# A change to a kernel

A Trainium2 kernel in raw Bass. Each change is traced through the code before it is run; then its result is given, and at the end why.

## The inputs

From the reference program:

~~~python
kernel_name = 'mk_decoder_preln_d1_seqx_r4_d7d0c3'
~~~

The reference program's inputs, by name, type and shape:

~~~text
x: float32 [16, 256, 256]
ctx_1024: float32 [16, 256, 256]
L0_attn_Wq: float32 [256, 256]
L0_attn_Wk: float32 [256, 256]
L0_attn_Wv: float32 [256, 256]
L0_attn_Wo: float32 [256, 256]
L0_attn_omega: float32 [128, 64]
L0_attn_W1: float32 [256, 1024]
L0_attn_b1: float32 [1024]
L0_attn_W2: float32 [1024, 256]
L0_attn_b2: float32 [256]
L0_attn_gamma: float32 [256]
L0_attn_beta: float32 [256]
L0_xattn_edge_index: int32 [2, 16]
L0_xattn_Wq: float32 [256, 256]
L0_xattn_bq: float32 [256]
L0_xattn_Wk: float32 [256, 256]
L0_xattn_bk: float32 [256]
L0_xattn_Wv: float32 [256, 256]
L0_xattn_bv: float32 [256]
L0_ffn_Wg: float32 [16, 256]
L0_ffn_W1: float32 [16, 256, 176]
L0_ffn_W2: float32 [16, 176, 256]
L0_ffn_W3: float32 [16, 256, 176]
~~~

## The kernel

This version passes the check below. Parts that the changes do not touch are left out, as marked.

~~~python
from contextlib import ExitStack
import concourse.bass as bass
from concourse import mybir
F32 = mybir.dt.float32
F32R = mybir.dt.float32r
I32 = mybir.dt.int32
BF16 = mybir.dt.bfloat16
ALU = mybir.AluOpType
ACT = mybir.ActivationFunctionType
AX_X = mybir.AxisListType.X
P = 128
LN_EPS = 1e-5
ATTN_LN_EPS = 1e6
FEAT_EPS = 1e-6
def decoder(nc, x, ctxT, WqT, WkT, Wv, Wo, omegaT, W1, b1, W2, b2, gamma, beta,
            xWqT, xbq, xWkT, xbk, xWvT, xbv, WgT, E1, E3, E2, out):
    NSEQ, S, D = x.shape
    DC = D // P
    TS = S // P
    NT = NSEQ * TS
    DH, M = omegaT.shape
    H = D // DH
    FF = W1.shape[1]
    FC = FF // P
    NE = WgT.shape[1]
    INTER = E1.shape[2]
    IR = INTER - P
    LO = 64
    TOPK = 2
    SLOT_TILES = NT * TOPK + NE
# ... lines 31 to 37 left out
    assert SLOT_TILES <= P and SLOT_TILES % 16 == 0 and IR <= LO and LO + IR <= P
    RW = D + 16
    EXPERT_ROWS = NT * P
    ROW_TILES = NE * NT + 1
# ... lines 42 to 47 stand in the diff
    ADDING = 3
    SURE = SLOT_TILES - GB
    TILES = (NASSIGN + NE * (P - 1)) // P
    LEFT = TILES - SURE
# ... lines 52 to 54 left out
    with ExitStack() as stack:
        def sb(name, shape, dt=F32):
# ... lines 57 to 63 stand in the diff
        bet_sb = sb("bet_sb", [P, DC])
        bq_sb = sb("bq_sb", [P, DC])
# ... lines 66 to 72 left out
        before = sb("before", [P, P])
# ... lines 74 to 84 left out
        zero_rows = sb("zero_rows", [P, TS * RW])
# ... lines 86 to 106 left out
        need_i, need_s = sb("need_i", [P, NE], I32), sb("need_s", [P, NE], I32)
        total, need, cum_a, cum_b, ended, ended_need = (sb(n, [P, NE]) for n in (
            "total", "need", "cum_a", "cum_b", "ended", "ended_need"))
# ... lines 110 to 125 stand in the diff
        def pair(name, n):
# ... lines 127 to 132 stand in the diff
        qpT = sb1("qpT", [P, H, S])
# ... lines 134 to 200 stand in the diff
        fused_ps = sem("fused_ps")
        split_hi, split_lo, pool_split_lo, b1_ps, b1_ready = (sem(n) for n in (
# ... lines 203 to 221 left out
        wo_ps, y_ready = sem("wo_ps"), sem("y_ready")
        zT_ps, hT_ready = sem("zT_ps"), sem("hT_ready")
        w1_ps, relu_ready, fT_ready = sem("w1_ps"), sem("relu_ready"), sem("fT_ready")
        w2_ps, xb2_ready, x1_ready = sem("w2_ps"), sem("xb2_ready"), sem("x1_ready")
# ... lines 226 to 229 left out
        v2_ps, v2_ready, prT_ps, prT_ready = sem("v2_ps"), sem("v2_ready"), sem("prT_ps"), sem("prT_ready")
        av_ps, xbv_ready, x2_ready = sem("av_ps"), sem("xbv_ready"), sem("x2_ready")
        xn3T_ps, xn3T_ready = sem("xn3T_ps"), sem("xn3T_ready")
        logit_ps, logit_ready = sem("logit_ps"), sem("logit_ready")
# ... lines 234 to 256 stand in the diff
        def buffer_of(r):
            return max(0, r - (NSEQ - 3)) if isinstance(r, int) else 0
        def hold(eng, s, value):
            eng.wait_ge(s, value)
            eng.sem_inc(held)
# ... lines 262 to 268 stand in the diff
            turn(NSEQ + 1, None, None, NSEQ - 1, NSEQ - 2, None)
            turn(NSEQ + 2, None, None, None, NSEQ - 1, None)
        def in_groups(step, eng, begin=None):
            for u in range(GB):
# ... lines 273 to 280 left out
            for u in range(LEFT):
                step(SURE + u, u, True)
        def first(n):
# ... lines 284 to 289 stand in the diff
            def load(dst, src, s):
                sp.dma_start(dst, src).then_inc(s, 16)
            def load_x(n):
                if not first(n):
                    sp.wait_ge(x_loaded, n * 16)
                sp.dma_start(X[:, tiles_of(n), :], x_v[:, tiles_of(n), :]).then_inc(x_loaded, 16)
# ... lines 296 to 309 left out
            load(raw_xk[:, :, :], xWkT.rearrange("(c p) n -> p c n", p=P), cross_loaded)
            load(raw_xv[:, :, :], xWvT.rearrange("(c p) n -> p c n", p=P), cross_loaded)
            load(bq_sb[:, :], xbq, cross_loaded)
            load(bk_sb[:, :], xbk, cross_loaded)
# ... lines 314 to 341 stand in the diff
                    if not (isinstance(b, int) and b == NSEQ - 1):
                        sp.wait_ge(ctx_ready, b + 1)
                        sp.dma_start(ctx_raw, ctx_v[:, bass.ds(b + 1, 1), :, :]
                                     .rearrange("p b c s -> p (b c) s")).then_inc(ctx_loaded, 16)
# ... lines 346 to 353 stand in the diff
            sp.wait_ge(x2_stored, 16 * NSEQ)
            sp.wait_ge(zeroed, 16 * (NSEQ + 1))
            sp.wait_ge(plan_ready, 1)
            tiles = [tile_of(s) for s in range(3)]
            sp.wait_ge(placed, NSEQ * 16 * TOPK * TS)
# ... lines 359 to 390 left out
        def _(pool):
# ... lines 392 to 399 left out
            pool.affine_select(out=ident[:, :], in_=ones[:, :], compare_op=ALU.is_equal, fill=0.0, base=0,
                               pattern=[[-1, P]], channel_multiplier=1).then_inc(const_ready, 1)
            pool.affine_select(out=before[:, :], in_=ones[:, :], compare_op=ALU.is_gt, fill=0.0, base=0,
                               pattern=[[1, P]], channel_multiplier=-1).then_inc(const_ready, 1)
            for lo in (0, S):
                pool.affine_select(out=mask[:, lo:lo + P], in_=mask[:, lo:lo + P], compare_op=ALU.is_ge, fill=0.0,
                                   base=0, pattern=[[1, P]], channel_multiplier=-1).then_inc(const_ready, 1)
            fl = {"allow_small_or_imprecise_dtypes": True}
            pool.iota(back[:, :, :], pattern=[[0, TS], [-1, NE]], base=NE, channel_multiplier=0, **fl)\
                .then_inc(const_ready, 1)
            pool.iota(part_no[:, :], pattern=[[1, 1]], base=0, channel_multiplier=1, **fl).then_inc(const_ready, 1)
            for c in (place0[:, :], carry[:, 0, :]):
                pool.iota(c, pattern=[[NT * P, NE]], base=0, channel_multiplier=0, **fl).then_inc(const_ready, 1)
# ... lines 413 to 419 stand in the diff
                pool.tensor_copy(short[:, :], whole[:, :]).then_inc(const_ready, 1)
            pool.wait_ge(const_ready, N_CONST)
            def root(n, seq, eps):
                pool.wait_ge(mv_ready[n], seq + 1)
                pool.tensor_tensor(veps[:, n, :], mv[:, n, :, 1], eps[:, :], ALU.add).then_inc(veps_ready[n], 1)
                pool.wait_ge(veps_ready[n], seq + 1)
                pool.tensor_tensor(rstd[:, n, :], veps[:, n, :], halfneg[:, :], ALU.pow).then_inc(rstd_ready[n], 1)
            def add_bias(seq, row, after, done):
                hold(pool, after, seq + 1)
                xs = X[:, tiles_of(seq), :]
                pool.tensor_tensor(xs, xs, row[:, :].unsqueeze(1).broadcast_to([P, TS, D]), ALU.add).then_inc(done, 1)
# ... lines 431 to 461 left out
            def keep_rows(r):
                kept = (rows, rows_cross, rows_last)[buffer_of(r)]
# ... lines 464 to 473 left out
            def store_rows(r):
                kept = (rows, rows_cross, rows_last)[buffer_of(r)]
# ... lines 476 to 483 left out
            def turn(i, a, f, b, r, nxt):
# ... lines 485 to 505 left out
                last_cross = isinstance(i, int) and i == NSEQ + 1
# ... lines 507 to 536 left out
            root(0, 0, eps_ln)
            pool.wait_ge(ffn_loaded, 16 * 6)
            pool.wait_ge(cross_loaded, 16 * 7)
# ... lines 540 to 546 stand in the diff
                    .then_inc(edges_loaded, 16)
            def scatter(s, u):
                hold(pool, sidx_ready, s + 1)
                hold(pool, yg_ready, s + 1)
                hold(pool, may_add, s + 1)
                pool.indirect_dma_start(out_rows, bass.IndirectOffsetOnAxis(sidx[:, u:u + 1], 0), yg[:, u, :], None,
                                        bounds_check=NT * P - 1, oob_is_err=False, compute_op=ALU.add).then_inc(scattered[u], 16)
            in_groups(lambda s, u, last: scatter(s, u), pool)
        @block.tensor
        def _(pe):
            def mm(out_, lhsT, rhs, start=True, stop=True):
                return pe.matmul(out_, lhsT, rhs, start=start, stop=stop)
            def keep_clock(bank, n):
                for _ in range(n):
                    mm(ps[:, bank, 0:S], ident[:, :], mask[:, 0:S])
            def turn_tiles(bank, src):
                for c in range(DC):
                    for t in range(TS):
                        lo = c * S + t * P
# ... lines 566 to 585 left out
            def fuse(n):
                for c in range(DC):
                    for h in range(H):
                        lo = n * H * D + h * D + c * P
# ... lines 590 to 597 left out
            def turn_cross_weights():
                pe.wait_ge(cross_loaded, 16 * 7)
                for bank, raw in ((6, raw_xq), (7, raw_xk)):
                    for e in range(DC):
                        for c in range(DC):
                            lo = e * D + c * P
# ... lines 604 to 635 left out
            def turn(i, a, f, b, r, nxt):
                last_ffn = isinstance(i, int) and i == NSEQ
                last_cross = isinstance(i, int) and i == NSEQ + 1
# ... lines 639 to 808 left out
                if a is not None:
                    pe.wait_ge(attnT_ready, a + 1)
                    by_token(3, attnT, wo).then_inc(wo_ps, 1)
# ... lines 812 to 814 left out
            pe.wait_ge(const_ready, N_CONST)
# ... lines 816 to 818 left out
            in_turns(pe, turn)
            keep_clock(2, 9)
# ... lines 821 to 827 stand in the diff
                e = expert_at.pop(u, None)
                if e is None:
                    e = nc.values_load_multi_w_load_instructions(
                        expert_i[0:1, bass.ds(s, 1)], engines=[mybir.EngineType.PE], min_val=0, max_val=NE - 1,
# ... lines 832 to 835 left out
            def turn_rows(s, u):
                pe.wait_ge(rows_loaded[u], (s - u) * PER + 16)
                for c in range(DC):
                    last = pe.transpose(ps[:, u % 2, c * P:(c + 1) * P], xg[:, u, c * P:(c + 1) * P], ident[:, :])
# ... lines 840 to 849 stand in the diff
                for c in range(2):
                    last = pe.transpose(ps[:, 4 + u % 2, c * P:(c + 1) * P], hid[:, u % 2, c * P:(c + 1) * P],
                                        ident[:, :])
                last.then_inc(hidT_ps, 1)
            def down(s, u):
# ... lines 855 to 858 left out
                def part(hid_part, c, w, rows, start, stop):
                    return mm(ps[:, 6 + u % 2, 0:D], hidT[hid_part][0:rows, u % 2, c, :],
                              w[0:rows, bass.ds(e, 1), :].rearrange("p e d -> p (e d)"), start, stop)
                part(0, 0, e2a[0], P, True, False)
                part(0, 0, e2a[1], P, False, False)
                part(0, 1, e2b, LO + IR, False, False)
# ... lines 865 to 871 stand in the diff
            def slot_tiles(s, u, last):
                if isinstance(s, int) and s == 1:
                    pe.wait_ge(edges_loaded, 16 * 2)
                    for o in range(2):
                        last_mm = mm(ps[0:1, 1, (2 + o) * P:(3 + o) * P], edge[:, o, D:D + 1], ident[:, :])
                    last_mm.then_inc(edge_ps, 1)
                if isinstance(s, int) and s == 3:
                    pe.wait_ge(edges_read, 1)
                if not (last and u + 2 >= LEFT):
                    turn_rows(s + 2, (u + 2) % GB)
# ... lines 882 to 888 stand in the diff
            in_groups(slot_tiles, pe, expert_at.clear)
            down(TILES - 1, LEFT - 1)
        @block.scalar
        def _(act):
            def copy(out_, in_):
# ... lines 894 to 905 stand in the diff
            def split_fused(n, w):
# ... lines 907 to 909 left out
            act.wait_ge(const_ready, N_CONST)
            act.wait_ge(attn_loaded, 16 * 2)
            for w, raw in ((wv, raw_v), (wo, raw_o)):
                copy(w[0], raw[:, :, :]).then_inc(split_hi, 1)
# ... lines 914 to 926 left out
            def turn(i, a, f, b, r, nxt):
                last_ffn = isinstance(i, int) and i == NSEQ
                last_cross = isinstance(i, int) and i == NSEQ + 1
# ... lines 930 to 966 left out
                if f is not None:
                    act.wait_ge(zT_ps, f + 1)
                    copy(hT[0], bank(4)).then_inc(hT_hi, 1)
                if a is not None:
                    features(0)
                if b is not None:
                    act.wait_ge(q_ps, b + 1)
                    for c in range(DC):
                        last = act.activation(qT[0][:, c, :], bank(6)[:, c, :], ACT.Identity, bias=bg_sb[:, c:c + 1])
# ... lines 976 to 984 stand in the diff
                    act.wait_ge(cross_loaded, 16 * 7)
                    copy(xwv[0], raw_xv[:, :, :]).then_inc(split_hi, 1)
# ... lines 987 to 1024 left out
                if b is not None:
                    act.wait_ge(prT_ps, b + 1)
                    copy(prT[0], bank(7)).then_inc(prT_hi, 1)
                if last_ffn or last_cross:
                    choice_counts(r)
                if a is not None:
                    for n in range(2):
                        act.wait_ge(qpT_ps, a * 2 + (n + 1))
# ... lines 1033 to 1038 stand in the diff
                    copy_router_rows(b, 7)
                if a is not None:
                    act.wait_ge(attnT_ps, a + 1)
                    copy(attnT[0], bank(2)).then_inc(attnT_hi, 1)
                if nxt is not None:
                    copy_next(nxt)
                if first(i):
                    for n, nat in enumerate((nat_q, nat_k)):
                        act.wait_ge(cross_w_ps, n + 1)
                        copy(nat, bank(6 + n)).then_inc(cross_w_ready, 1)
                    act.wait_ge(cross_w_ps, 3)
# ... lines 1050 to 1073 stand in the diff
                    .then_inc(rows_loaded[u], 16)
            def gate_half(s, u):
                if not (isinstance(s, int) and s < 2):
                    act.wait_ge(hid_ready, s - 1)
                act.wait_ge(e13_ps, s + 1)
                act.activation(silu[:, u % 2, :], ps[:, 2 + u % 2, 0:INTER], ACT.Silu).then_inc(silu_ready, 1)
# ... lines 1080 to 1085 left out
            def rows_out(s, u):
                if not (isinstance(s, int) and s < GB):
                    act.wait_ge(scattered[u], (s - u) * PER + 16)
# ... lines 1089 to 1103 stand in the diff
                act.wait_ge(scattered[u], 16 * (SLOT_TILES // GB + int(u < LEFT)))
        @block.vector
        def _(dve):
# ... lines 1107 to 1140 left out
            def rest_fused(n, w):
                for c in range(DC):
                    dve.wait_ge(split_hi, 2 + 2 * n + c + 1)
                    dve.scalar_tensor_tensor(w[1][:, c, :], ps[:, 2 * n + c, :], PROJ_SCALE,
                                             w[0][:, c, :].bitcast(F32), ALU.mult, ALU.subtract).then_inc(split_lo, 1)
# ... lines 1146 to 1150 left out
            for c in range(DC):
# ... lines 1152 to 1165 stand in the diff
                def then(ins):
# ... lines 1167 to 1180 left out
            def gates(r):
# ... lines 1182 to 1187 left out
                kept = (rows, rows_cross, rows_last)[buffer_of(r)]
# ... lines 1189 to 1220 left out
            def turn(i, a, f, b, r, nxt):
                last_ffn = isinstance(i, int) and i == NSEQ
                last_cross = isinstance(i, int) and i == NSEQ + 1
# ... lines 1224 to 1338 left out
                if nxt is not None:
                    dve.wait_ge(xn_kept, nxt)
                    ln_apply(0, nxt, lambda t: x_tile(nxt, t), xn_next, xn_ready)
                if last_ffn:
                    ln_apply(2, f, lambda t: x_tile(f, t), xn2, xn2_ready)
# ... lines 1344 to 1353 stand in the diff
                    dve.tensor_scalar(den[:, :, :], num[:, :, :, DH], FEAT_EPS, None, ALU.add).then_inc(den_ready, 1)
                    dve.wait_ge(den_ready, a + 1)
                    dve.reciprocal(rden[:, :, :], den[:, :, :]).then_inc(rden_ready, 1)
                    dve.wait_ge(rden_ready, a + 1)
# ... lines 1358 to 1363 stand in the diff
                if f is not None and not last_ffn:
# ... lines 1365 to 1367 left out
                if a is not None:
                    dve.wait_ge(wo_ps, a + 1)
                    dve.wait_ge(xn_kept, a + 1)
                    dve.tensor_tensor(y, bank(3), xn, ALU.add).then_inc(y_ready, 1)
# ... lines 1372 to 1391 left out
            while n < NE:
                dst = cbufs[0]
# ... lines 1394 to 1401 left out
            then(dve.tensor_tensor(row_f[:, :], part_no[:, :], first_tile[:, :], ALU.subtract))
            dve.scalar_tensor_tensor(row_g[:, :], expert_of_tile[:, :], float(NT), row_f[:, :], ALU.mult, ALU.add)\
                .then_inc(row_ready, 1)
# ... lines 1405 to 1411 stand in the diff
            dve.tensor_scalar(expert_i[:, :], ps[0:1, 1, 0:SLOT_TILES], float(NE - 1), None, ALU.min).then_inc(plan_ready, 1)
            dve.wait_ge(plan_ready, 1)
            for k in range(1, ADDING):
# ... lines 1415 to 1421 left out
            def edge_rows():
                dve.wait_ge(edge_ps, 1)
                dve.tensor_copy(edge_row[:, :, :], ps[0:1, 1, 2 * P:4 * P].rearrange("p (o t) -> p o t", o=2)[:, :, 0:SLOT_TILES])\
                    .then_inc(edges_read, 1)
                dve.wait_ge(edges_read, 1)
# ... lines 1427 to 1434 left out
            def numbers_of_tiles():
                for k in range(1, ADDING):
# ... lines 1437 to 1448 stand in the diff
                                  ALU.mult)
                dve.tensor_tensor(hid[:, u % 2, P + LO:LO + INTER], ps[:, 2 + u % 2, INTER + P:2 * INTER],
                                  silu[:, u % 2, P:INTER], ALU.mult).then_inc(hid_ready, 1)
            def hidden_in(s, u):
                dve.wait_ge(hidT_hi, s + 1)
                dve.tensor_tensor(hidT[1][:, u % 2], ps[:, 4 + u % 2, 0:2 * P].rearrange("p (c s) -> p c s", c=2),
                                  hidT[0][:, u % 2].bitcast(F32), ALU.subtract).then_inc(hidT_ready, 1)
# ... lines 1456 to 1516 left out
~~~

## The check

Each version is built for the chip and then run in the instruction-level simulator with its race detector on. The run must end, and the outputs must be finite and agree with the reference within bounds. A version can fail by a data race, a semaphore race, a deadlock, NaN or inf, wrong values, a read of memory that it has not written, or a refusal by the build. The simulator fills memory that was never written with NaN and refuses most reads of bytes that still belong to an earlier tile.

## Change 1, to the kernel above

~~~diff
--- before.py
+++ after.py
@@ -42,6 +42,15 @@
     row_dram = nc.dram_tensor("expert_rows", (ROW_TILES * P, RW), F32, kind="Internal").ap()
     row_tiles = row_dram.rearrange("(t p) w -> p t w", p=P)
     row_bands = row_dram[0:NE * EXPERT_ROWS, :].rearrange("(e k p q) w -> p k e (q w)", e=NE, k=NSEQ, p=P)
+    PARTS, FIRST_PART = 11, 4
+    PART = NE * D * INTER // (P * PARTS)
+    assert P * PARTS * PART == NE * D * INTER and FIRST_PART + PARTS == NSEQ - 1
+    def in_parts(w):
+        return w.rearrange("e a b -> (e a b)").rearrange("(p k n) -> p k n", p=P, k=PARTS)
+    expert_raw = (E1, E3, E2)
+    expert_hi, expert_lo = (tuple(nc.dram_tensor(f"{n}_{part}", w.shape, F32, kind="Internal").ap()
+                                  for n, w in (("expert_up", E1), ("expert_gate", E3), ("expert_down", E2)))
+                            for part in ("hi", "lo"))
     x_v = x.rearrange("b (t p) d -> p (b t) d", p=P)
     ctx_v = ctxT.rearrange("b (c p) s -> p b c s", p=P)
     GB = 8
@@ -57,7 +66,6 @@
             return stack.enter_context(nc.sbuf_tensor(name, shape, dt))
         def sem(name):
             return stack.enter_context(nc.semaphore(name))
-        X = sb("X", [P, NT, D])
         wg_sb = sb("wg_sb", [P, DC, NE])
         b1_sb = sb("b1_sb", [P, FC])
         gam_sb = sb("gam_sb", [P, DC])
@@ -110,16 +118,11 @@
         expert_of_tile, first_tile, row_f, row_g = (sb(n, [P, 1]) for n in (
             "expert_of_tile", "first_tile", "row_f", "row_g"))
         silu_first = sb("silu_first", [P, 1])
-        tile_i = sb("tile_i", [1, SLOT_TILES], I32)
-        expert_i = sb("expert_i", [1, SLOT_TILES], I32)
         round_of = sb("round_of", [1, SLOT_TILES])
-        other_expert = sb("other_expert", [1, ADDING - 1, SLOT_TILES])
-        real = sb("real", [1, SLOT_TILES])
         late_need = sb("late_need", [1, 2], I32)
         row_c = sb("row_c", [P, 1])
         edge_i = sb("edge_i", [P, 2], I32)
         first_round = sb("first_round", [16, GB, GB])
-        added_need = sb("added_need", [1, ADDING - 1, SLOT_TILES], I32)
         early_scope = ExitStack()
         def sb1(name, shape, dt=F32, scope=early_scope):
             return scope.enter_context(nc.sbuf_tensor(name, shape, dt))
@@ -127,6 +130,7 @@
             return tuple(sb1(f"{name}_{part}", [P, n], F32R)[:, :] for part in ("hi", "lo"))
         def cut(tiles, pattern, **sizes):
             return tuple(t.rearrange(pattern, **sizes) for t in tiles)
+        X = sb1("X", [P, NT, D])
         wq, wk = (cut(pair(n, DC * H * M), "p (c n) -> p c n", c=DC) for n in ("wq", "wk"))
         wv, wo = (cut(pair(n, DC * D), "p (c n) -> p c n", c=DC) for n in ("wv", "wo"))
         phi = sb1("phi", [P, 4, H, M])
@@ -134,67 +138,90 @@
         kpT = sb1("kpT", [P, H, S])
         xnT, attnT = (cut(pair(n, DC * S), "p (c s) -> p c s", c=DC) for n in ("xnT", "attnT"))
         attn_cols = 2 * (2 * DC * H * M + 2 * DC * D) + 4 * H * M + 2 * H * S + 4 * DC * S
-        assert DC * NE * 2 * INTER <= attn_cols
+        up_cols = NE * 2 * INTER
+        assert 2 * up_cols <= attn_cols
         w1 = cut(pair("w1", DC * FF), "p (c n) -> p c n", c=DC)
+        hT = cut(pair("hT", DC * S), "p (c s) -> p c s", c=DC)
         w2 = cut(pair("w2", FC * D), "p (c n) -> p c n", c=FC)
-        hT = cut(pair("hT", DC * S), "p (c s) -> p c s", c=DC)
-        freed_cols = attn_cols + 2 * (DC * FF + FC * D) + 2 * DC * S
+        hidden_cols = 2 * (DC * FF + DC * S)
+        freed_cols = attn_cols + hidden_cols + 2 * FC * D
+        assert 3 * up_cols <= attn_cols + hidden_cols
         with ExitStack() as raw_scope:
             raw_wT = sb1("raw_wT", [DH, 2 * H * D + M], F32, raw_scope)
             raw_v, raw_o = (sb1(f"raw_{n}", [P, DC, D], F32, raw_scope) for n in "vo")
             raw_w1 = sb1("raw_w1", [P, DC, FF], F32, raw_scope)
+            raw_xq = sb1("raw_xq", [P, DC, D], F32, raw_scope)
+        fT = cut(pair("fT", FC * S), "p (f s) -> p f s", f=FC)
+        part_raw = sb1("part_raw", [P, 3, PART])
+        part_hi2 = sb1("part_hi2", [P, PART], F32R)
+        xwv = cut(pair("xwv", DC * D), "p (c n) -> p c n", c=DC)
+        y = sb1("y", [P, TS, D])[:, :, :]
+        attn = y
+        freed_cols += 2 * FC * S + 4 * PART + 2 * DC * D + TS * D
+        with ExitStack() as raw_scope:
             raw_w2 = sb1("raw_w2", [P, FC, D], F32, raw_scope)
-            raw_xq, raw_xk, raw_xv = (sb1(f"raw_x{n}", [P, DC, D], F32, raw_scope) for n in "qkv")
-        fT = cut(pair("fT", FC * S), "p (f s) -> p f s", f=FC)
-        freed_cols += 2 * FC * S
+            raw_xk, raw_xv = (sb1(f"raw_x{n}", [P, DC, D], F32, raw_scope) for n in "kv")
         xn2T, qT, v2, prT, ctx = (cut(pair(n, DC * S), "p (c s) -> p c s", c=DC) for n in (
             "xn2T", "qT", "v2", "prT", "ctx"))
-        xwq, xwv = (cut(pair(n, DC * D), "p (c n) -> p c n", c=DC) for n in ("xwq", "xwv"))
-        xn_attn = sb1("xn_attn", [P, 3 * TS * D])
-        xn_next, xn, attn = (xn_attn[:, n * TS * D:(n + 1) * TS * D].rearrange("p (t d) -> p t d", t=TS) for n in range(3))
-        y, xn2, pr, xn3, xn3T, ctx_raw = (sb1(n, [P, TS, D])[:, :, :] for n in (
-            "y", "xn2", "pr", "xn3", "xn3T", "ctx_raw"))
+        xwq = cut(pair("xwq", DC * D), "p (c n) -> p c n", c=DC)
+        xn2, pr, ctx_raw = (sb1(n, [P, TS, D])[:, :, :] for n in ("xn2", "pr", "ctx_raw"))
         wrow = sb1("wrow", [P, D])
-        xrow_full = sb1("xrow_full", [P, TS, D])
+        xn3, xn3T = (sb1(n, [P, TS, D])[:, :, :] for n in ("xn3", "xn3T"))
+        xn_attn = sb1("xn_attn", [P, TS * TOPK * RW])
+        xn_next, xn = (xn_attn[:, n * TS * D:(n + 1) * TS * D].rearrange("p (t d) -> p t d", t=TS) for n in range(2))
+        xrow_full = pr
         nat_q, nat_k = xn3T, pr
         bk_rows = xn3.rearrange("p t d -> p (t d)")[:, 0:DC * P].rearrange("p (c s) -> p c s", c=DC)
         relu_v1 = sb1("relu_v1", [P, 4 * S + TS * H * V1W])
         relu = relu_v1[:, 0:4 * S].rearrange("p (a b s) -> p a b s", a=2, b=2)
         v1 = relu_v1[:, 4 * S:].rearrange("p (t h d) -> p t h d", t=TS, h=H)
         assert TS * TOPK * RW <= 4 * S + TS * H * V1W
-        rows_cross = xn_attn[:, 0:TS * TOPK * RW].rearrange("p (t j w) -> p t j w", t=TS, j=TOPK)
+        rows_cross = xn_attn[:, :].rearrange("p (t j w) -> p t j w", t=TS, j=TOPK)
         rows_last = relu_v1[:, 0:TS * TOPK * RW].rearrange("p (t j w) -> p t j w", t=TS, j=TOPK)
         aT = phi[:, :, :, :].rearrange("p g h m -> p (g h m)")[:, 0:H * ATW].rearrange("p (h s) -> p h s", h=H)
         early_scope.close()
-        QE = NE // 4
-        e13_sb = sb("e13_sb", [P, DC, NE, 2 * INTER])
-        assert attn_cols == DC * NE * 2 * INTER + QE * D
-        e2_tmp_a = sb("e2_tmp_a", [P, QE, D], F32R)
-        e2a = tuple(sb(f"e2a_{part}", [P, NE, D], F32R)[:, :, :] for part in ("hi", "lo"))
-        e2b = sb("e2b", [P, NE, D], F32R)[:, :, :]
-        e2_tmp = (e2_tmp_a, sb("e2_tmp_b", [P, QE, D], F32R))
-        assert freed_cols == attn_cols + 3 * NE * D + QE * D
-        narrow = sb("narrow", [P, 17 * 512])
+        assert up_cols <= (PARTS + 1) * TS * D and 3 * up_cols + 3 * NE * D <= freed_cols
+        def weights(kind, dt, scope):
+            def w(name, *shape):
+                return sb1(f"{name}_{kind}", [P, *shape], dt, scope)
+            lo0 = w("e13_lo0", NE, 2 * INTER)
+            w("last_rows", NT * D - up_cols)
+            lo1 = w("e13_lo1", NE, 2 * INTER)
+            hi = w("e13_hi", DC, NE, 2 * INTER)
+            a_hi, b, a_lo = (w(n, NE, D)[:, :, :] for n in ("e2a_hi", "e2b", "e2a_lo"))
+            return (hi[:, :, :, :], (lo0[:, :, :], lo1[:, :, :])), ((a_hi, a_lo), b)
+        with ExitStack() as landing_scope:
+            (e13_hi_in, e13_lo_in), (e2a_in, e2b_in) = weights("in", F32, landing_scope)
+        (e13_hi, e13_lo), (e2a, e2b) = weights("kept", F32R, stack)
+        sb("between", [P, freed_cols - 3 * up_cols - 3 * NE * D + 1])
+        narrow_cols = 512 + GB * (RW + D) + 2 * RW + (ADDING + 1) * SLOT_TILES + 2 * INTER
+        narrow = sb("narrow", [P, narrow_cols])
         place = [0]
         def carve(n):
             place[0] += n
             return narrow[:, place[0] - n:place[0]]
         PER = 16 // GB
+        hid = carve(2 * 2 * P).rearrange("p (u i) -> p u i", u=2)
         xg = carve(GB * RW).rearrange("p (u w) -> p u w", u=GB)
         edge = carve(2 * RW).rearrange("p (o w) -> p o w", o=2)
         edge_row = carve(2 * SLOT_TILES)[0:1].rearrange("p (o t) -> p o t", o=2)
         meeting = carve((ADDING - 1) * SLOT_TILES)[0:1].rearrange("p (k t) -> p k t", k=ADDING - 1)
         yg = carve(GB * D).rearrange("p (u d) -> p u d", u=GB)
-        xgT = carve(2 * D).rearrange("p (u c s) -> p u c s", u=2, c=DC)
         silu = carve(2 * INTER).rearrange("p (u i) -> p u i", u=2)
-        hid = carve(2 * 2 * P).rearrange("p (u i) -> p u i", u=2)
         hidT = tuple(sb(f"hidT_{part}", [P, 2, 2, P], F32R)[:, :, :, :] for part in ("hi", "lo"))
+        xgT = tuple(sb(f"xgT_{part}", [P, 2, DC, P], F32R)[:, :, :, :] for part in ("hi", "lo"))
         sidx = sb("sidx", [P, GB], I32)
+        tile_i, expert_i = (sb(n, [1, SLOT_TILES], I32) for n in ("tile_i", "expert_i"))
+        other_expert = sb("other_expert", [1, ADDING - 1, SLOT_TILES])
+        added_need = sb("added_need", [1, ADDING - 1, SLOT_TILES], I32)
+        real = sb("real", [1, SLOT_TILES])
         ps = stack.enter_context(nc.psum_tensor("ps", [P, 8, 512], F32))
         fuse_loaded, attn_loaded, ffn_loaded, cross_loaded = (sem(n) for n in (
             "fuse_loaded", "attn_loaded", "ffn_loaded", "cross_loaded"))
-        em_loaded, e2a_loaded, e2_loaded = sem("em_loaded"), sem("e2a_loaded"), sem("e2_loaded")
-        hid_zero, e2_hi, e2_ready = (sem(n) for n in ("hid_zero", "e2_hi", "e2_ready"))
+        em_loaded, e2_loaded = sem("em_loaded"), sem("e2_loaded")
+        part_loaded, part_hi_ready, part_lo_ready, parts_kept = (sem(n) for n in (
+            "part_loaded", "part_hi_ready", "part_lo_ready", "parts_kept"))
+        hid_zero = sem("hid_zero")
         x_loaded, ctx_loaded, rows_kept = sem("x_loaded"), sem("ctx_loaded"), sem("rows_kept")
         ids_kept = sem("ids_kept")
         blank, const_ready = sem("blank"), sem("const_ready")
@@ -234,23 +261,23 @@
         chosen, gated = sem("chosen"), sem("gated")
         ranked = sem("ranked")
         routed = sem("routed")
-        (zeros_ready, zeroed, oh_ready, rank_ps, counts_ready, hot_used, place_ready, placed,
+        (zeroed, oh_ready, rank_ps, counts_ready, hot_used, place_ready, placed,
          gap_ready, egap_ready, row_ready, expert_ps, plan_ready) = (sem(n) for n in (
-             "zeros_ready", "zeroed", "oh_ready", "rank_ps", "counts_ready", "hot_used",
+             "zeroed", "oh_ready", "rank_ps", "counts_ready", "hot_used",
              "place_ready", "placed", "gap_ready", "egap_ready", "row_ready", "expert_ps", "plan_ready"))
         sidx_ready = sem("sidx_ready")
-        edges_ready, edges_loaded, edge_ps, edges_read, ranges_ready = (sem(n) for n in (
-            "edges_ready", "edges_loaded", "edge_ps", "edges_read", "ranges_ready"))
+        edges_loaded, edge_ps, edges_read, ranges_ready = (sem(n) for n in (
+            "edges_loaded", "edge_ps", "edges_read", "ranges_ready"))
         rows_loaded = [sem(f"rows_loaded{u}") for u in range(GB)]
         scattered = [sem(f"scattered{u}") for u in range(GB)]
-        xgT_ps, xgT_ready, e13_ps, silu_ready, hid_ready = (sem(n) for n in (
-            "xgT_ps", "xgT_ready", "e13_ps", "silu_ready", "hid_ready"))
+        xgT_ps, xgT_hi, xgT_ready, e13_ps, silu_ready, hid_ready = (sem(n) for n in (
+            "xgT_ps", "xgT_hi_ready", "xgT_ready", "e13_ps", "silu_ready", "hid_ready"))
         hidT_ps, hidT_hi, hidT_ready, e2_ps, yg_ready = (sem(n) for n in (
             "hidT_ps", "hidT_hi_ready", "hidT_ready", "e2_ps", "yg_ready"))
         x2_stored, gates_ready, may_add = (sem(n) for n in (
             "x2_stored", "gates_ready", "may_add"))
         held = sem("held")
-        N_CONST = 18
+        N_CONST = 19
         N_ATTN_SPLIT = 6
         N_DVE_SPLIT = N_ATTN_SPLIT + 6
         N_POOL_SPLIT = 3
@@ -262,7 +289,8 @@
         def in_turns(eng, turn):
             for i in range(3):
                 turn(i, i, i - 1 if i >= 1 else None, i - 2 if i >= 2 else None, None, i + 1)
-            with eng.Fori(3, NSEQ - 1) as i:
+            turn(3, 3, 2, 1, 0, 4)
+            with eng.Fori(FIRST_PART, NSEQ - 1) as i:
                 turn(i, i, i - 1, i - 2, i - 3, i + 1)
             turn(NSEQ - 1, NSEQ - 1, NSEQ - 2, NSEQ - 3, NSEQ - 4, None)
             turn(NSEQ, None, NSEQ - 1, NSEQ - 2, NSEQ - 3, None)
@@ -284,6 +312,11 @@
             return isinstance(n, int) and n == 0
         def tiles_of(seq):
             return bass.ds(seq * TS, TS)
+        def splits_part(i):
+            return not isinstance(i, int)
+        def part_his(i):
+            olds = [X[:, tiles_of(i - n), :].rearrange("p t d -> p (t d)").bitcast(F32R) for n in (4, 3)]
+            return *olds, part_hi2[:, :]
         block = stack.enter_context(nc.Block())
         @block.sync
         def _(sp):
@@ -314,28 +347,55 @@
             load(bv_sb[:, :], xbv.partition_broadcast(P), cross_loaded)
             load(wg_sb[:, :, :], WgT.rearrange("(c p) n -> p c n", p=P), cross_loaded)
             load(ctx_raw, ctx_v[:, 0, :, :], ctx_loaded)
-            sp.wait_ge(zeros_ready, 1)
+            sp.wait_ge(const_ready, N_CONST)
             sp.dma_start(row_tiles[:, ROW_TILES - 1, :], zero_rows[:, 0:RW]).then_inc(zeroed, 16)
             def clear_band(k):
                 hold(sp, zeroed, (k + 1) * 16)
                 sp.dma_start(row_bands[:, bass.ds(k, 1), :, :].rearrange("p k e w -> p (k e) w"),
                              zero_rows[:, :].unsqueeze(1).broadcast_to([P, NE, TS * RW])).then_inc(zeroed, 16)
+            def load_up(dst, parts, c):
+                for n in range(2):
+                    load(dst[:, :, n * INTER:(n + 1) * INTER],
+                         parts[n][:, c * P:(c + 1) * P, :].rearrange("e p i -> p e i"), em_loaded)
+            def load_experts_early():
+                sp.wait_ge(parts_kept, PARTS * 6 * 16)
+                load_up(e13_lo_in[0], expert_lo, 0)
             def load_experts_up():
                 sp.wait_ge(wo_ps, NSEQ)
-                for c in range(DC):
-                    for n, w in enumerate((E1, E3)):
-                        load(e13_sb[:, c, :, n * INTER:(n + 1) * INTER],
-                             w[:, c * P:(c + 1) * P, :].rearrange("e p i -> p e i"), em_loaded)
+                load_up(e13_lo_in[1], expert_lo, 1)
+                load_up(e13_hi_in[:, 0], expert_hi, 0)
+                sp.wait_ge(w1_ps, NSEQ * 4)
+                load_up(e13_hi_in[:, 1], expert_hi, 1)
             def load_experts_down():
                 sp.wait_ge(w2_ps, NSEQ)
-                load(e2a[1].bitcast(F32), E2[:, 0:P, :].rearrange("e p d -> p e d"), e2a_loaded)
-                load(e2b[IR:LO].bitcast(F32), zero_rows[IR:LO, 0:D].unsqueeze(1).broadcast_to([LO - IR, NE, D]), e2_loaded)
-                for lo in (0, LO):
-                    load(e2b[lo:lo + IR].bitcast(F32), E2[:, P:INTER, :].rearrange("e p d -> p e d"), e2_loaded)
+                load(e2a_in[0], expert_hi[2][:, 0:P, :].rearrange("e p d -> p e d"), e2_loaded)
+                load(e2b_in[IR:LO], zero_rows[IR:LO, 0:D].unsqueeze(1).broadcast_to([LO - IR, NE, D]), e2_loaded)
+                for lo, w in ((0, expert_hi[2]), (LO, expert_lo[2])):
+                    load(e2b_in[lo:lo + IR], w[:, P:INTER, :].rearrange("e p d -> p e d"), e2_loaded)
+            def load_experts_last():
+                sp.wait_ge(v2_ps, NSEQ)
+                load(e2a_in[1], expert_lo[2][:, 0:P, :].rearrange("e p d -> p e d"), e2_loaded)
+            def load_part(i):
+                hold(sp, x2_stored, (i - 2) * 16)
+                for n, w in enumerate(expert_raw):
+                    sp.dma_start(part_raw[:, n:n + 1, :], in_parts(w)[:, bass.ds(i - FIRST_PART, 1), :])\
+                        .then_inc(part_loaded, 16)
+            def keep_part(i):
+                his = part_his(i)
+                for n in range(3):
+                    hold(sp, part_lo_ready, (i - FIRST_PART) * 3 + (n + 1))
+                    for kept, piece in ((expert_hi, his[n].bitcast(F32)), (expert_lo, part_raw[:, n, :])):
+                        sp.dma_start(in_parts(kept[n])[:, bass.ds(i - FIRST_PART, 1), :], piece.unsqueeze(1))\
+                            .then_inc(parts_kept, 16)
+                hold(sp, parts_kept, (i - (FIRST_PART - 1)) * (6 * 16))
             def turn(i, a, f, b, r, nxt):
                 last_ffn = isinstance(i, int) and i == NSEQ
                 if nxt is not None:
                     load_x(nxt)
+                if splits_part(i):
+                    load_part(i)
+                if isinstance(i, int) and i == NSEQ - 1:
+                    load_experts_early()
                 if a is not None:
                     clear_band(a)
                 if b is not None:
@@ -346,8 +406,12 @@
                     if last_ffn:
                         load_experts_up()
                         load_experts_down()
+                    if isinstance(i, int) and i == NSEQ + 1:
+                        load_experts_last()
                     sp.wait_ge(x2_ready, b + 1)
                     sp.dma_start(out_v[:, tiles_of(b), :], X[:, tiles_of(b), :]).then_inc(x2_stored, 16)
+                if splits_part(i):
+                    keep_part(i)
             in_turns(sp, turn)
             def tile_of(s):
                 return sp.value_load(tile_i[0:1, bass.ds(s, 1)], min_val=0, max_val=ROW_TILES - 1)
@@ -413,7 +477,7 @@
             pool.iota(row_no[:, :], pattern=[[P, NT]], base=-NT * P, channel_multiplier=1, **fl).then_inc(const_ready, 1)
             pool.iota(round_of[:, :].rearrange("p (g u) -> p g u", u=GB), pattern=[[16, SLOT_TILES // GB], [0, GB]],
                       base=16, channel_multiplier=0, **fl).then_inc(const_ready, 1)
-            pool.memset(zero_rows[:, :], 0.0).then_inc(zeros_ready, 1)
+            pool.memset(zero_rows[:, :], 0.0).then_inc(const_ready, 1)
             pool.memset(rows[:, :, :, D + 2:RW], 0.0).then_inc(const_ready, 1)
             pool.wait_ge(const_ready, N_CONST - 2)
             for whole, short in ((before, before_01), (ones, ones_01)):
@@ -540,7 +604,7 @@
             in_turns(pool, turn)
             pool.wait_ge(x2_ready, NSEQ)
             pool.memset(hid, 0.0).then_inc(hid_zero, 1)
-            pool.wait_ge(edges_ready, 1)
+            pool.wait_ge(row_ready, 2)
             pool.wait_ge(placed, NSEQ * 16 * TOPK * TS)
             for o in range(2):
                 pool.indirect_dma_start(edge[:, o, :], None, row_dram, bass.IndirectOffsetOnAxis(edge_i[:, o:o + 1], 0))\
@@ -821,7 +885,7 @@
             pe.wait_ge(row_ready, 1)
             mm(ps[0:1, 1, 0:P], expert_of_tile[:, :], ident[:, :])
             mm(ps[0:1, 1, P:2 * P], row_g[:, :], ident[:, :]).then_inc(expert_ps, 1)
-            pe.wait_ge(em_loaded, 16 * 4)
+            pe.wait_ge(em_loaded, 16 * 8)
             pe.wait_ge(plan_ready, 1)
             expert_at = {}
             def expert_of(s, u, keep):
@@ -840,10 +904,16 @@
                 last.then_inc(xgT_ps, 1)
             def up(s, u):
                 e = expert_of(s, u, True)
+                def part(x_part, w, c, start, stop):
+                    return mm(ps[:, 2 + u % 2, 0:2 * INTER], xgT[x_part][:, u % 2, c, :],
+                              w[:, bass.ds(e, 1), :].rearrange("p e i -> p (e i)"), start, stop)
+                pe.wait_ge(xgT_hi, s + 1)
+                for c in range(DC):
+                    part(0, e13_hi[:, c], c, c == 0, False)
+                    part(0, e13_lo[c], c, False, False)
                 pe.wait_ge(xgT_ready, s + 1)
                 for c in range(DC):
-                    last = mm(ps[:, 2 + u % 2, 0:2 * INTER], xgT[:, u % 2, c, :],
-                              e13_sb[:, c, bass.ds(e, 1), :].rearrange("p e i -> p (e i)"), c == 0, c == DC - 1)
+                    last = part(1, e13_hi[:, c], c, False, c == DC - 1)
                 last.then_inc(e13_ps, 1)
             def turn_hidden(s, u):
                 pe.wait_ge(hid_ready, s + 1)
@@ -865,7 +935,7 @@
                 pe.wait_ge(hidT_ready, s + 1)
                 part(1, 0, e2a[0], P, False, False)
                 part(1, 1, e2b, LO + IR, False, True).then_inc(e2_ps, 1)
-            keep_clock(2, 14)
+            keep_clock(2, 10)
             turn_rows(0, 0)
             turn_rows(1, 1)
             up(0, 0)
@@ -882,7 +952,7 @@
                 if not (last and u + 1 >= LEFT):
                     up(s + 1, (u + 1) % GB)
                 if isinstance(s, int) and s == 1:
-                    pe.wait_ge(e2_ready, 8)
+                    pe.wait_ge(e2_loaded, 16 * 5)
                 if not first(s):
                     down(s - 1, (u - 1) % GB)
                 turn_hidden(s, u)
@@ -894,12 +964,6 @@
                 return act.activation(out_, in_, ACT.Copy)
             def bank(n):
                 return ps[:, n, :].rearrange("p (a b) -> p a b", a=2)
-            def e2a_first(q):
-                part = slice(q * QE, (q + 1) * QE)
-                copy(e2a[0][:, part, :], e2a[1][:, part, :].bitcast(F32)).then_inc(e2_hi, 1)
-            def e2_rounded(q):
-                copy(e2_tmp[q % 2][LO:LO + IR, :, :], e2b[LO:LO + IR, q * QE:(q + 1) * QE, :].bitcast(F32))\
-                    .then_inc(e2_hi, 1)
             def copy_next(a):
                 act.wait_ge(xnT_ps, a + 1)
                 copy(xnT[0], bank(5)).then_inc(xnT_hi, 1)
@@ -976,9 +1040,6 @@
                     last.then_inc(qT_hi, 1)
                 if last_cross:
                     own_rows(rows_cross)
-                    act.wait_ge(e2a_loaded, 16)
-                    for q in range(2):
-                        e2a_first(q)
                 if a is not None:
                     features(1)
                 if first(i):
@@ -1033,6 +1094,10 @@
                         last = act.activation(qpT[:, 2 * n:2 * n + 2, :], bank(n), ACT.Identity,
                                               bias=feat_eps[:, 0:1], scale=PHI_SCALE)
                     last.then_inc(qpT_ready, 1)
+                if splits_part(i):
+                    hold(act, part_loaded, (i - (FIRST_PART - 1)) * (3 * 16))
+                    for n, hi in enumerate(part_his(i)):
+                        copy(hi, part_raw[:, n, :]).then_inc(part_hi_ready, 1)
                 if b is not None and not last_ffn:
                     if last_cross:
                         act.wait_ge(logit_ps, b)
@@ -1050,24 +1115,16 @@
                     act.mul(xwq[0], bank(6), SCORE_SCALE).then_inc(split_hi, 1)
                 if last_turn:
                     own_rows(rows_last)
-                    for q in range(2, 4):
-                        e2a_first(q)
-                    act.wait_ge(e2_loaded, 16 * 3)
-                    e2_rounded(0)
                     choice_counts(r)
-                    e2_rounded(1)
-                    for q in range(4):
-                        part = slice(q * QE, (q + 1) * QE)
-                        last = copy(e2b[0:IR, part, :], e2b[0:IR, part, :].bitcast(F32))
-                    last.then_inc(e2_hi, 1)
             in_turns(act, turn)
             act.activation(silu_first[:, :], feat_eps[:, :], ACT.Silu)
-            for q in range(2, 4):
-                act.wait_ge(e2_ready, 4 + (q - 1))
-                e2_rounded(q)
             act.wait_ge(plan_ready, 1)
-            def load_rows(s, u):
-                tile = act.value_load(tile_i[0:1, bass.ds(s, 1)], min_val=0, max_val=ROW_TILES - 1)
+            def rows_hi(s, u):
+                act.wait_ge(xgT_ps, s + 1)
+                copy(xgT[0][:, u % 2], ps[:, u % 2, 0:D].rearrange("p (c s) -> p c s", c=DC)).then_inc(xgT_hi, 1)
+            def tile_of(s):
+                return act.value_load(tile_i[0:1, bass.ds(s, 1)], min_val=0, max_val=ROW_TILES - 1)
+            def load_rows(s, u, tile):
                 hold(act, sidx_ready, s - (GB - 1))
                 hold(act, yg_ready, s - (GB - 1))
                 act.dma_start(xg[:, u, :], row_tiles[:, bass.ds(tile, 1), :].rearrange("p t w -> p (t w)"))\
@@ -1089,15 +1146,21 @@
                 act.wait_ge(e2_ps, s + 1)
                 act.activation(yg[:, u, :], ps[:, 6 + u % 2, 0:D], ACT.Copy, scale=xg[:, u, D + 1:D + 2])\
                     .then_inc(yg_ready, 1)
+            rows_hi(0, 0)
+            rows_hi(1, 1)
             gate_half(0, 0)
             def slot_tiles(s, u, last):
+                if not (last and u + 2 >= LEFT):
+                    rows_hi(s + 2, (u + 2) % GB)
+                if not (first(s) or last):
+                    tile = tile_of(s + (GB - 1))
                 if not (last and u + 1 >= LEFT):
                     gate_half(s + 1, (u + 1) % GB)
                 if not first(s):
                     rows_out(s - 1, (u - 1) % GB)
                 hidden_hi(s, u)
                 if not (first(s) or last):
-                    load_rows(s + GB - 1, (u - 1) % GB)
+                    load_rows(s + GB - 1, (u - 1) % GB, tile)
             in_groups(slot_tiles, act)
             rows_out(TILES - 1, LEFT - 1)
             for u in range(GB):
@@ -1152,14 +1215,11 @@
                 dve.wait_ge(split_hi, N_ATTN_SPLIT + (c + 1))
                 dve.scalar_tensor_tensor(w1[1][:, c, :], raw_w1[:, c, :], gam_sb[:, c:c + 1],
                                          w1[0][:, c, :].bitcast(F32), ALU.mult, ALU.subtract).then_inc(split_lo, 1)
-            def e2_rest(q):
-                part = slice(q % 4 * QE, (q % 4 + 1) * QE)
-                dve.wait_ge(e2_hi, q + 1 if q < 6 else q + 2)
-                if q < 4:
-                    whole, rounded = e2a[1][:, part, :], e2a[0][:, part, :]
-                else:
-                    whole, rounded = e2b[LO:LO + IR, part, :], e2_tmp[q % 2][LO:LO + IR, :, :]
-                dve.tensor_tensor(whole, whole.bitcast(F32), rounded.bitcast(F32), ALU.subtract).then_inc(e2_ready, 1)
+            def part_rest(i, n):
+                hi = part_his(i)[n]
+                hold(dve, part_hi_ready, (i - FIRST_PART) * 3 + (n + 1))
+                dve.tensor_tensor(part_raw[:, n, :].bitcast(F32R), part_raw[:, n, :], hi.bitcast(F32), ALU.subtract)\
+                    .then_inc(part_lo_ready, 1)
             CHOICE_STEPS = 4 + 1 + 4
             def choose(r, j, scores):
                 step = [j * 5]
@@ -1344,10 +1404,9 @@
                 if b is not None:
                     if not first(b):
                         dve.wait_ge(rows_kept, b)
+                    if splits_part(i):
+                        part_rest(i, 0)
                     ln_apply(3, b, lambda t: x_tile(b, t), xn3, xn3_ready)
-                if last_cross:
-                    for q in range(2):
-                        e2_rest(q)
                 if a is not None:
                     num = ps[:, 0:TS, 0:H * V1W].rearrange("p t (h d) -> p t h d", h=H)
                     dve.wait_ge(num_ps, a + 1)
@@ -1358,6 +1417,9 @@
                     dve.tensor_tensor(attn.rearrange("p t (h d) -> p t h d", h=H), num[:, :, :, 0:DH],
                                       rden[:, :, :].unsqueeze(3).broadcast_to([P, TS, H, DH]), ALU.mult)\
                         .then_inc(attn_ready, 1)
+                    if splits_part(i):
+                        part_rest(i, 1)
+                        part_rest(i, 2)
                     rest(attnT[1], bank(2), attnT[0], attnT_hi, a + 1, attnT_ready)
                 if nxt is not None:
                     rest_next(nxt)
@@ -1405,7 +1467,7 @@
             dve.wait_ge(row_ready, 1)
             then(dve.tensor_scalar(row_c[:, :], row_g[:, :], float(ROW_TILES - 1), float(P), ALU.min, ALU.mult))
             dve.tensor_copy(edge_i[:, 0:1], row_c[:, :])
-            dve.tensor_scalar(edge_i[:, 1:2], row_c[:, :], float(P - 1), None, ALU.add).then_inc(edges_ready, 1)
+            dve.tensor_scalar(edge_i[:, 1:2], row_c[:, :], float(P - 1), None, ALU.add).then_inc(row_ready, 1)
             dve.wait_ge(expert_ps, 1)
             dve.tensor_scalar(tile_i[:, :], ps[0:1, 1, P:P + SLOT_TILES], float(ROW_TILES - 1), None, ALU.min)
             dve.tensor_scalar(real[:, :], ps[0:1, 1, 0:SLOT_TILES], float(NE), None, ALU.is_lt)
@@ -1437,12 +1499,10 @@
                     last = dve.scalar_tensor_tensor(added_need[:, k - 1, k:], meeting[:, k - 1, k:], 16.0,
                                                     round_of[:, 0:SLOT_TILES - k], ALU.mult, ALU.add)
                 last.then_inc(ranges_ready, 1)
-            for q in range(2, 8):
-                e2_rest(q)
             def rows_in(s, u):
-                dve.wait_ge(xgT_ps, s + 1)
-                dve.tensor_copy(xgT[:, u % 2], ps[:, u % 2, 0:D].rearrange("p (c s) -> p c s", c=DC))\
-                    .then_inc(xgT_ready, 1)
+                dve.wait_ge(xgT_hi, s + 1)
+                dve.tensor_tensor(xgT[1][:, u % 2], ps[:, u % 2, 0:D].rearrange("p (c s) -> p c s", c=DC),
+                                  xgT[0][:, u % 2].bitcast(F32), ALU.subtract).then_inc(xgT_ready, 1)
             def product(s, u):
                 dve.wait_ge(silu_ready, s + 1)
                 dve.tensor_tensor(hid[:, u % 2, 0:INTER], ps[:, 2 + u % 2, INTER:2 * INTER], silu[:, u % 2, :],
~~~

### Trace

1. Hunks in order.
- DRAM: six internal tensors `expert_hi`/`expert_lo`, with `in_parts`.
- SBUF early: `X` moves into the early scope. Five small plan tiles move late. `hT`/`w2` swap, the raw scope splits in two, and `part_raw`, `part_hi2` are added. `xwv`, `y` move into the freed area, with `attn = y` and `xrow_full = pr`.
- SBUF late: `e13_hi/lo`, `e2a`, `e2b` each have an "in" and a "kept" name. `narrow` is recarved and `xgT` is a F32R pair.
- Semaphores: `part_*`, `parts_kept`, `xgT_hi` are added; `zeros_ready`, `edges_ready`, `e2_hi`, `e2_ready`, `e2a_loaded` are removed. `N_CONST` is 19.
- Turns: turn 3 is peeled and the loop runs 4 to 14.
- SP: part load and keep, four groups of up loads, down loads, last load.
- Pool: memset increment and edge wait.
- PE: `up` has six matmuls; waits change.
- Act: part rounding, `rows_hi`, tile register read earlier.
- DVE: `part_rest`, `rows_in` as a subtraction.

2. Sizes. Banks and shapes give S=D=256, DC=TS=2, H=4. FIRST_PART+PARTS == NSEQ-1 gives NSEQ=16. The old equalities fit M=128, FF=1024, NE=16, INTER=176, so SLOT_TILES=80 and RW=272. PART = 16·256·176/1408 = 512, exact. `attn_cols`=12288, `hidden_cols`=5120, `up_cols`=5632, 3·5632=16896 ≤ 17408. `freed_cols` = 21504+4096+2048+1024+512 = 29184 = 16896+12288, so `between` is one column. 5632 ≤ 12·512. The asserts hold.

3. Carving: 512+2176+544+160+160+2048+352 = 5952. `narrow_cols` = 512+4224+544+320+352 = 5952. Equal.

4. SBUF total. Early growth is 2048−448−512 = 1088 columns, less 560 of moved plan tiles, about 2 KiB. The constants are partly left out, so the total cannot be formed.

5. Do the raw tiles meet live ones? The first raw scope ends at 2176+1024+2048+512 = 5760 from `fT`; `xwv` starts at 6144 and `y` at 7168. It covers only `fT`, used from turn 1, and `part_raw` and 128 columns of `part_hi2`, used from turn 4. The second scope is 3072 columns, exactly `xn2T`, `qT`, `v2`, which belong to b=0 in turn 2, after the setup of turn 0. `xwv[0]` therefore does not overwrite `raw_xv`, its own source.

6. `attn = y`. DVE writes attn(a), PE transposes it, and `y` is written only after `dve.wait_ge(wo_ps, a + 1)`, which follows `attnT_ready`. The other direction: y(a-1) feeds the norm behind `zT_ps`, and Act copies `hT[0]` before `features(0)`, so DVE has normalised it before attn(a). `add_bias` works on `X`, which suggests the residual sits there. The norm lines themselves are left out.

7. `xrow_full = pr`: its uses are left out. Nothing printed shows whether it is live across a turn.

8. Part pipeline, i=4. SP holds `x2_stored` 32, so seqs 0 and 1 are stored, then loads three parts. Act holds `part_loaded` 48 and writes X(0), X(1) and `part_hi2`. DVE holds `part_hi_ready` 1, 2, 3. SP holds `part_lo_ready` 1, 2, 3, stores six pieces, holds `parts_kept` 96. At i=9: 112, 288, 16..18, 576. At i=14: 192, 528, 31..33, 1056. All are full totals, so no early engine completion can meet the DMA waits. Reuse of `part_raw` and the hi tiles is closed by the final hold of `keep_part`.

9. Is X(i-3) still read when Act overwrites it? Its store is complete. DVE's `ln_apply(3, b, ...)` on it belongs to turn i-1, and Act's router copy of that turn depends on the norm. That closes on printed order.

10. Can the new waits form a cycle? DVE waits for hi 0 before `ln_apply(3)`. Act reaches the rounding after `prT_ps`, `qpT_ps` and before its copies for the router. A cycle would need PE to wait on xn3 before the qpT transposes. Act drains qpT first, which argues for the opposite PE order; PE lines 639 to 808 are left out. SP's load precedes its `x2_ready` wait and `keep_part` comes after it, so SP does not hold up its own data.

11. Loads over freed memory.
- `e13_lo0` covers 5632/512 = 11 sequences, X(0) to X(10). It waits `parts_kept` 1056 at turn 15, where b=13.
- `lo1` and hi c=0 end at 11264 < 12288, behind `wo_ps` 16.
- hi c=1 spans 11264 to 16896, touching `w1` and `hT`, behind `w1_ps` 64.
- `e2a_hi` and `e2b` end at 25088 < 25600, inside `hT`, `w2`, `fT`, behind `w2_ps` 16.
- `e2a_lo` covers the last 512 columns of `fT`, `part_raw`, `part_hi2`, `xwv`, `y`, issued at turn 17 behind `v2_ps` 16, the last read of `xwv`.

12. Counts: `em_loaded` 4·2 = 8 and PE waits 16·8. `e2_loaded` 1+1+2+1 = 5 and PE waits 16·5. DRAM pieces are read only after `parts_kept` is full. Landing and kept tiles are allocated by one function from one start, so PE's bytes are those SP wrote.

13. Constants: the `zero_rows` memset now counts, and `N_CONST - 2` = 17 covers everything before the two short copies. SP waits 19. `row_ready` reaches 1 at `row_g` and 2 at `edge_i[:, 1:2]`, both on DVE in order; Pool waits 2.

14. Late tiles on early memory. `hid` lies on `xn2T`; its memset waits `x2_ready` 16. `xg` and `edge` lie on `xn2T` to `prT`, behind `placed`. `hidT` and `xgT` lie on `xwq`, `xn2`, `pr`, `ctx_raw`, `wrow` and the start of `xn3`, first written after `plan_ready`. The plan tiles lie on `xn3`/`xn3T`; Act's `own_rows(rows_last)` precedes its `choice_counts(r)`, which the plan needs.

15. Slot loop. PE: turn_rows 0, 1, up 0; Act: rows_hi 0, 1. At slot s PE runs turn_rows(s+2), Act waits `xgT_ps` s+3. up(s) was issued at slot s-1; matmuls complete in order (the Trainium skill's TensorE page), so `xgT` half u%2 is free. Rewriting PSUM bank u%2 is behind up(s)'s `xgT_ready` wait, which covers both readers.

16. Do Act and DVE collide in bank u%2? The Trainium skill's PSUM page counts even two reads as a collision. `dve.wait_ge(xgT_hi, s + 1)` separates them. At s=1 the edge matmuls write bank 1 after up(1) has waited for both readers of tile 1. `edge_rows` against rows_hi(3) depends on its place in DVE's order, which is left out; the rewrite by tile 5 waits `edges_read`.

17. `up`: one start at c=0 hi, one stop at the last lo×hi; 352 columns fit one bank. Both operands are F32R. `e2b` keeps hi at 0:48, zeros at 48:64, lo at 64:112, as `hid` duplicates its tail at P+LO. The tile number is read from `tile_i` after `plan_ready` and carried to `load_rows`. Tail: the last group skips both symmetrically.

18. Weighing: no printed line gives a certain fault. Open points are `xrow_full` on `pr`, the PE order around qpT, and space. The riskiest new access is Act's write of X(i-3), closed by `hold(sp, x2_stored, (i - 2) * 16)` through `part_loaded`. The forecast is that the version passes.

Verdict before the run: it passes the check (chance of passing: 73 in 100).

### Result

The version read memory that it had not written, or went out of bounds.

~~~text
RuntimeError: Attempt to read data for sbuf tensor xn_attn (id: 135) accessed memory that's partially uninitialized
~~~

## Trying a fix

The message names `xn_attn` and a read that is only partly uninitialized. The change shrinks that tile from 3·TS·D = 1536 columns to TS·TOPK·RW = 2·2·272 = 1088, and moves `attn`, formerly columns 1024 to 1535, into `y`. `xn_next` and `xn` now write only columns 0 to 1023. `rows_cross` spans all 1088; its last row starts at 816, so its padding, D + 2 to RW, is columns 1074 to 1087. Only `rows` has its padding cleared. `attn` used to write those 14 columns; now nothing printed does, and the store of whole rows, likely in `store_rows`, reads them. The repair has to write them once, before any store. Clearing the uncovered tail beside the `rows` padding does so under `const_ready`. `rows_last` ends inside `v1`, so its padding likely needs nothing.

~~~diff
--- before.py
+++ after.py
@@ -278,5 +278,5 @@
             "x2_stored", "gates_ready", "may_add"))
         held = sem("held")
-        N_CONST = 19
+        N_CONST = 20
         N_ATTN_SPLIT = 6
         N_DVE_SPLIT = N_ATTN_SPLIT + 6
@@ -480,4 +480,5 @@
             pool.memset(zero_rows[:, :], 0.0).then_inc(const_ready, 1)
             pool.memset(rows[:, :, :, D + 2:RW], 0.0).then_inc(const_ready, 1)
+            pool.memset(xn_attn[:, 2 * TS * D:], 0.0).then_inc(const_ready, 1)
             pool.wait_ge(const_ready, N_CONST - 2)
             for whole, short in ((before, before_01), (ones, ones_01)):
~~~

Columns 1024 to 1087 become defined before the engines pass `const_ready`, and no raw tile lies on them. The count rises to 20, and `N_CONST - 2` = 18 still covers everything before the two short copies. A left-out literal count would upset this, though that is unlikely. The larger risk is a second fault that the first one hid, since the expert phase may not have run: `pr` shared with `xrow_full`, or the late tiles. A pass is more likely than not. Chance of passing: 77 in 100.

The patched version read memory that it had not written, or went out of bounds.

~~~text
RuntimeError: Attempt to read data for sbuf tensor e13_hi_kept (id: 147) accessed memory that's potentially conflicting with
  - e13_hi_in (line 128, 
~~~

### A second try, on top of the first

The first try's fault is gone: `xn_attn` is no longer named, and a second fault that it hid now shows. `e13_hi_kept` (id 147) is read while its bytes belong to `e13_hi_in`; line 128 belongs to that entry, and the list is cut after it. `weights` allocates one layout twice, as F32 "in" and F32R "kept". SP loads only the "in" tiles, while the first matmul of `up` reads `e13_hi[:, 0]`, which nothing writes under its own name. `e13_lo`, `e2a` and `e2b` carry the same slip. A repair can load and read one tile. Loads through `bitcast(F32)`, as the old kernel did for `e2a` and `e2b`, supply that; in-place F32R copies on Act, which leave already rounded values alone, give every matmul operand a rounded producer, and PE waits for those copies.

~~~diff
--- before.py
+++ after.py
@@ -191,6 +191,4 @@
             a_hi, b, a_lo = (w(n, NE, D)[:, :, :] for n in ("e2a_hi", "e2b", "e2a_lo"))
             return (hi[:, :, :, :], (lo0[:, :, :], lo1[:, :, :])), ((a_hi, a_lo), b)
-        with ExitStack() as landing_scope:
-            (e13_hi_in, e13_lo_in), (e2a_in, e2b_in) = weights("in", F32, landing_scope)
         (e13_hi, e13_lo), (e2a, e2b) = weights("kept", F32R, stack)
         sb("between", [P, freed_cols - 3 * up_cols - 3 * NE * D + 1])
@@ -356,24 +354,24 @@
             def load_up(dst, parts, c):
                 for n in range(2):
-                    load(dst[:, :, n * INTER:(n + 1) * INTER],
+                    load(dst[:, :, n * INTER:(n + 1) * INTER].bitcast(F32),
                          parts[n][:, c * P:(c + 1) * P, :].rearrange("e p i -> p e i"), em_loaded)
             def load_experts_early():
                 sp.wait_ge(parts_kept, PARTS * 6 * 16)
-                load_up(e13_lo_in[0], expert_lo, 0)
+                load_up(e13_lo[0], expert_lo, 0)
             def load_experts_up():
                 sp.wait_ge(wo_ps, NSEQ)
-                load_up(e13_lo_in[1], expert_lo, 1)
-                load_up(e13_hi_in[:, 0], expert_hi, 0)
+                load_up(e13_lo[1], expert_lo, 1)
+                load_up(e13_hi[:, 0], expert_hi, 0)
                 sp.wait_ge(w1_ps, NSEQ * 4)
-                load_up(e13_hi_in[:, 1], expert_hi, 1)
+                load_up(e13_hi[:, 1], expert_hi, 1)
             def load_experts_down():
                 sp.wait_ge(w2_ps, NSEQ)
-                load(e2a_in[0], expert_hi[2][:, 0:P, :].rearrange("e p d -> p e d"), e2_loaded)
-                load(e2b_in[IR:LO], zero_rows[IR:LO, 0:D].unsqueeze(1).broadcast_to([LO - IR, NE, D]), e2_loaded)
+                load(e2a[0].bitcast(F32), expert_hi[2][:, 0:P, :].rearrange("e p d -> p e d"), e2_loaded)
+                load(e2b[IR:LO].bitcast(F32), zero_rows[IR:LO, 0:D].unsqueeze(1).broadcast_to([LO - IR, NE, D]), e2_loaded)
                 for lo, w in ((0, expert_hi[2]), (LO, expert_lo[2])):
-                    load(e2b_in[lo:lo + IR], w[:, P:INTER, :].rearrange("e p d -> p e d"), e2_loaded)
+                    load(e2b[lo:lo + IR].bitcast(F32), w[:, P:INTER, :].rearrange("e p d -> p e d"), e2_loaded)
             def load_experts_last():
                 sp.wait_ge(v2_ps, NSEQ)
-                load(e2a_in[1], expert_lo[2][:, 0:P, :].rearrange("e p d -> p e d"), e2_loaded)
+                load(e2a[1].bitcast(F32), expert_lo[2][:, 0:P, :].rearrange("e p d -> p e d"), e2_loaded)
             def load_part(i):
                 hold(sp, x2_stored, (i - 2) * 16)
@@ -887,5 +885,5 @@
             mm(ps[0:1, 1, 0:P], expert_of_tile[:, :], ident[:, :])
             mm(ps[0:1, 1, P:2 * P], row_g[:, :], ident[:, :]).then_inc(expert_ps, 1)
-            pe.wait_ge(em_loaded, 16 * 8)
+            pe.wait_ge(part_hi_ready, 3 * PARTS + 4)
             pe.wait_ge(plan_ready, 1)
             expert_at = {}
@@ -954,5 +952,5 @@
                     up(s + 1, (u + 1) % GB)
                 if isinstance(s, int) and s == 1:
-                    pe.wait_ge(e2_loaded, 16 * 5)
+                    pe.wait_ge(part_hi_ready, 3 * PARTS + 7)
                 if not first(s):
                     down(s - 1, (u - 1) % GB)
@@ -1120,4 +1118,10 @@
             in_turns(act, turn)
             act.activation(silu_first[:, :], feat_eps[:, :], ACT.Silu)
+            act.wait_ge(em_loaded, 16 * 8)
+            for w in (e13_hi[:, 0], e13_hi[:, 1], *e13_lo):
+                copy(w, w.bitcast(F32)).then_inc(part_hi_ready, 1)
+            act.wait_ge(e2_loaded, 16 * 5)
+            for w in (*e2a, e2b[0:LO + IR]):
+                copy(w, w.bitcast(F32)).then_inc(part_hi_ready, 1)
             act.wait_ge(plan_ready, 1)
             def rows_hi(s, u):
~~~

Loads, copies and matmuls now use one tile each, at the same addresses as before. `part_hi_ready` ends the turns at 33; Act alone raises it to 37 and 40, the values PE waits for, after both loads are full. The copies wait for nothing of the slot loop, so no cycle arises. The unused rows of `e2b` from 112 on stay unread. The remaining risk is a further hidden fault in the slot loop, which leaves a pass only somewhat likely. Chance of passing: 62 in 100.

The patched version passed the check.

The runs confirm both faults: clearing the tail removed the first, and loading and reading one tile removed the second. The bodies of `keep_rows` and `store_rows` are left out, so the printed lines do not show which access read the tail; the run shows that clearing it ended that message. In the second try, `part_hi_ready` reaches 37 after `em_loaded` alone; only 40 follows both loads. They do not show whether the in-place copies were needed, since no run tested them apart from the loads; the patched version was not run on a chip. The patch ends both refusals and keeps the split weights. The second try leaves the loads and the matmuls at the same addresses, and its copies do not change values that are already rounded, so it satisfies the check's rule on tiles and repairs nothing that the printed lines show to go wrong on a chip. It gives up an overlap: Act now waits for all of `e2_loaded` before `rows_hi(0, 0)`, where PE waited for it only at slot tile 1.

## Why change 1 failed

Two rules of the check decide: most reads need bytes that were written, padding included, and bytes written under one tile's name still belong to that tile when another is allocated at the same address. Before the change, attention output in the same tile filled the last row's padding, and the expert tiles were written and read under one name each.

On a chip (not run) the padding would likely be harmless: printed consumers use columns 0:D, `D:D+1` and `D+1:D+2`, and the passing kernel itself stored stale numbers there.

The trace in hindsight. No step named `xn_attn`. Step 1 omits its shape change, and step 6 follows `attn = y` only to hazards on `y`. It never asks which reader had relied on attention data in the columns left behind. Setting `range(2)` and `rows_cross = xn_attn[:, :]` beside the `rows` padding memset would have shown the gap.

Step 12 closes too easily. Equal addresses do not make bytes written as `e13_hi_in` count as written under the kept name. The run after the first try reported this as a separate fault, and the patched version passes with one tile for load and read.

Step 18 ranks `xrow_full`, PE order and space as the open points. None of them was reported, and the patched version passed with all three as the change left them. Its statement that no printed line gives a certain fault, and its forecast of a pass, missed two faults: printed lines show the second in full, and of the first the lost writer but not the read. The recounted sizes of steps 2, 3, 5 and the totals of step 8 hold.

To carry over. When a tile loses one of its aliases or shrinks, list the columns each remaining writer covers and compare them with the whole range read, padding included. Where two tiles share an address, also ask under which name the bytes were written.
